# A change to a kernel

A Trainium2 kernel in raw Bass. Each change is traced through the code before it is run; then its result is given, and at the end why.

## The inputs

From the reference program:

~~~python
kernel_name = 'mk_recurrent_d1_jaxref_r8_f99f9f'
_drawn_inputs = setup_inputs
def setup_inputs(seed: int=0):
    np.random.seed(seed)
    _w = jnp.asarray
    def _L0_attn_setup():
        import jax, jax.numpy as jnp
        import numpy as np
        B, S, E, H = (2, 256, 256, 16)
        D = E // H
        ROPE_BASE = 10000.0
        def rotate_half(x):
            x1 = x[..., ::2]
            x2 = x[..., 1::2]
            return jnp.stack((-x2, x1), axis=-1).reshape(x.shape[:-1] + (x.shape[-1],))
        def rope_cos_sin(seq_len, head_dim, start_pos=0):
            inv_freq = 1.0 / ROPE_BASE ** (jnp.arange(0, head_dim, 2, dtype=jnp.float32) / head_dim)
            positions = jnp.arange(start_pos, start_pos + seq_len, dtype=jnp.float32)
            freqs = jnp.outer(positions, inv_freq)
            emb = jnp.concatenate([freqs, freqs], axis=-1)
            return (emb[None, None].astype(jnp.float32), emb)
        key = jax.random.key(seed)
        k1, k2, k3 = jax.random.split(key, 3)
        x = jax.random.normal(k1, (B, S, E), dtype=jnp.float32)
        Wqkv = jax.random.normal(k2, (3 * E, E), dtype=jnp.float32) * E ** (-0.5)
        Wout = jax.random.normal(k3, (E, E), dtype=jnp.float32) * E ** (-0.5)
        return {'x': x, 'Wqkv': Wqkv, 'Wout': Wout}
    _L0_attn_in = _L0_attn_setup()
    def _L0_ffn_setup():
        import jax, jax.numpy as jnp
        import numpy as np
        NUM_ACT = 2
        key = jax.random.key(seed)
        k1, k2, k3, k4, k5 = jax.random.split(key, 5)
        B, S, D, I, E = (4, 64, 256, 512, 8)
        x = jax.random.normal(k1, (B, S, D), dtype=jnp.float32)
        gate_w = jax.random.normal(k2, (E, D), dtype=jnp.float32) * 0.02
        w1 = jax.random.normal(k3, (E, I, D), dtype=jnp.float32) * 0.02
        w2 = jax.random.normal(k4, (E, D, I), dtype=jnp.float32) * 0.02
        w3 = jax.random.normal(k5, (E, I, D), dtype=jnp.float32) * 0.02
        return {'x': x, 'gate_w': gate_w, 'w1': w1, 'w2': w2, 'w3': w3}
    _L0_ffn_in = _L0_ffn_setup()
    _d = {'L0_attn_x': _L0_attn_in['x'], 'L0_attn_Wqkv': _L0_attn_in['Wqkv'], 'L0_attn_Wout': _L0_attn_in['Wout'], 'L0_ffn_gate_w': _L0_ffn_in['gate_w'], 'L0_ffn_w1': _L0_ffn_in['w1'], 'L0_ffn_w2': _L0_ffn_in['w2'], 'L0_ffn_w3': _L0_ffn_in['w3']}
    _x0 = _d['L0_attn_x']
    _d['L0_attn_x'] = jax.random.normal(jax.random.fold_in(jax.random.key(seed), 1), (4, 1024, 256), dtype=_x0.dtype)
    del _x0
    return _d
def setup_inputs(seed=0):
    import zlib
    import numpy as np
    out = dict(_drawn_inputs(seed))
    spreads = {}
    factors = {'L0_attn_Wqkv': 8.0,
     'L0_attn_Wout': 8.0,
     'L0_ffn_gate_w': 8.0,
     'L0_ffn_w1': 8.0,
     'L0_ffn_w2': 8.0,
     'L0_ffn_w3': 8.0}
    for name, (base, spread) in spreads.items():
        noise = np.random.default_rng([zlib.crc32(name.encode()), seed]).standard_normal(out[name].shape)
        drawn = base * np.exp(spread * noise) if base else spread * noise
        out[name] = jnp.asarray(drawn.astype(out[name].dtype))
    for name, factor in factors.items():
        out[name] = (out[name] * factor).astype(out[name].dtype)
    return out
~~~

## The kernel

This version passes the check below. Parts that the changes do not touch are left out, as marked.

~~~python
import concourse.bass as bass
from concourse import mybir
from contextlib import ExitStack
import numpy as np
F32 = mybir.dt.float32
F16 = mybir.dt.float16
BF16 = mybir.dt.bfloat16
I32 = mybir.dt.int32
U32 = mybir.dt.uint32
ALU = mybir.AluOpType
ACT = mybir.ActivationFunctionType
AX = mybir.AxisListType.X
ABSMAX = bass.bass_isa.ReduceOp.absmax
P = 128
B, S, D = 4, 1024, 256
T = B * S
NT = T // P
H = 16
HD = D // H
E = 8
NI = 512
QG = 3 * D + E
CLEARED = 10
# ... lines 24 to 26 left out
    def __init__(self, loop, at):
        self.loop, self.at = loop, at
    def __sub__(self, k):
        return type(self)(self.loop, self.at - k)
    def times(self, k, plus=0):
        return self.share(1, k, plus)
    def share(self, n, k, plus=0):
        rest = self.at // n * k + plus
        return rest if self.loop is None else self.loop * (self.STRIDE // n * k) + rest
    def quarters(self, k, plus=0):
        return self.share(4, k, plus)
    def eighths(self, k, plus=0):
# ... lines 39 to 41 left out
def project(nc, bank, x, wqg, rope_cos, rope_sin, ident_h, ident32_h, masks_h, qT_d, kT_d, v_d, ident, ident_f, masks, xall, xhl, logits,
            pow2, xg_d, ranks_h, small_h, rank_f, small, token_ids, xhl_id):
    with ExitStack() as ctx:
        def sb(name, shape, dt):
            return ctx.enter_context(nc.sbuf_tensor(name, shape, dt))
        def sem(name):
            return ctx.enter_context(nc.semaphore(name))
# ... lines 49 to 99 left out
        def _(sp):
# ... lines 101 to 115 left out
            def passed(n):
                if n.loop is not None:
                    sp.sem_inc(s["sp_passed"], 1)
            def step(n, u):
                tv, tq = n - ROPE, n - STORE
                row, pair, clear = tv.times(P), (tq - 1).times(P), n.quarters(CLEARED * P)
                if n.loop is not None:
                    row, pair, clear = sp.snap(row), sp.snap(pair), sp.snap(clear)
# ... lines 124 to 161 left out
            def step(n, u):
                t, b, v = n - ROPE, (u - ROPE) % 2, (u - ROPE) % 4
                if live(t):
                    pool.wait_ge(s["rope_done"], t.times(2, 2))
                    after(pool, s["qk_lo"], t.times(2, -6))
                    pool.tensor_tensor(qk[:, v], by_cos[:, b], by_sin[:, b], ALU.add).then_inc(s["qk_done"], 1)
                if live(n):
                    pool.wait_ge(s["hi_done"], n.times(1, 1))
                    pool.tensor_tensor(xhl[:, n.times(1), D:2 * D], xn[:, u % 2], xhl[:, n.times(1), 0:D], ALU.subtract).then_inc(s["lo_done"], 1)
# ... lines 171 to 212 left out
        def _(dve):
# ... lines 214 to 254 left out
            def step(n, u):
# ... lines 256 to 259 left out
                if live(t):
                    dve.wait_ge(s["qk_hi"], t.times(2, 2))
                    for (aug, part, o) in ((qaug, 2, 0), (kaug, 1, D)):
                        dve.tensor_tensor(aug[:, b, :, part, :], qk[:, v, o:o + D].rearrange("p (h d) -> p h d", d=HD), aug[:, b, :, 0, :],
                                          ALU.subtract).then_inc(s["qk_lo"], 1)
                t, b = n - ROPE, (u - ROPE) % 2
                if live(t):
# ... lines 267 to 270 left out
                    dve.tensor_tensor(by_cos[:, b].rearrange("p (h d) -> p h d", d=HD), src, cs, ALU.mult).then_inc(s["rope_done"], 1)
                    sn = sin_sb[:, t.times(1), :].rearrange("p (o d e) -> p o d e", o=1, e=2).broadcast_to([P, 2 * H, HD // 2, 2])
                    rot = ps_qk[b][:].rearrange("p (h d e) -> p h d e", d=HD // 2, e=2)[:, :, :, ::-1]
                    dve.tensor_tensor(by_sin[:, b].rearrange("p (h d e) -> p h d e", d=HD // 2, e=2), rot, sn, ALU.mult).then_inc(s["rope_done"], 1)
                t, c, h = n - STORE, ((u - STORE) % 4) // 2, ((u - STORE) % 2) * P
                if live(t):
                    dve.wait_ge(s["aug_done"], t.times(1, 1))
                    dve.wait_ge(s["k_out%d" % c], t.quarters(16, 16))
                    dve.tensor_copy(kst[:, c, :, h:h + P], ps_tk[:].bitcast(F16).rearrange("p (h t) -> p h t", h=8)).then_inc(s["k_evac"], 1)
# ... lines 280 to 288 left out
        def _(pe):
            pe.wait_ge(s["weight_done"], 8)
            pe.wait_ge(s["const_in"], 80)
            def step(n, u):
                t, b = n - TURN, (u - TURN) % 2
                if live(t):
                    pe.wait_ge(s["lo_done"], t.times(1, 1))
                    after(pe, s["xT_done"], t.times(1, -1))
                    for c in range(4):
                        m = pe.matmul(ps_x[b][:, 0:256].bitcast(F16)[:, c * P:(c + 1) * P], xhl[:, t.times(1), c * P:(c + 1) * P], ident[:],
                                      is_transpose=True, start=True, stop=True)
                    m.then_inc(s["xtr_done"], 1)
                t, b = n - PRODUCT, (u - PRODUCT) % 2
                if live(t):
# ... lines 303 to 306 left out
                    for k in range(2):
                        for m_, (xo, w) in enumerate(terms):
                            first, last = k == 0 and m_ == 0, k == 1 and m_ == 2
# ... lines 310 to 313 left out
                if live(t):
# ... lines 315 to 317 left out
                    for aug, ps in ((qaug, ps_tq), (kaug, ps_tk)):
                        for c in range(8):
                            m = pe.matmul(ps[:].bitcast(F16)[:, c * P:(c + 1) * P], aug[:, b, 2 * c:2 * c + 2].rearrange("p h e d -> p (h e d)"), ident[:],
                                          is_transpose=True, start=True, stop=True)
                    m.then_inc(s["aug_done"], 1)
            pipeline(pe, step)
# ... lines 324 to 354 stand in the diff
        w = S - P * j
        if w > 512:
            units += [(j, [h], c, w // 2) for c in (0, w // 2) for h in range(GH)]
        elif w > 256:
            units += [(j, [h], 0, w) for h in range(GH)]
        else:
            units += [(j, [h, h + 2], 0, w) for h in range(2)]
    assert all(h % 2 == n % 2 for n, u in enumerate(units) for h in u[1])
# ... lines 363 to 384 stand in the diff
    for e in seq:
        if e[0] in "MST":
            slots[e[:2]] = n % RING
            n += 1
    seq = [e for e in seq if e[0] not in "MT" or (next_max if e[2] == 1 else after_next)]
    return seq, slots
def last_unit(j):
    return max(n for n in range(NU) if UNITS[n][0] == j)
assert NU == 44 and LEAD % 2 == 1
SEQ, SLOT = order(True, True)
BEFORE_LAST_SEQ, _ = order(True, False)
LAST_SEQ, _ = order(False, False)
def previous(seq, before, at):
    slot = SLOT[seq[at][:2]]
    for back, events in ((0, seq[:at]), (1, before)):
        for f in reversed(events):
            if f[0] in "MST" and SLOT[f[:2]] == slot:
                return f, back
NBLK = 39
SLOT_BLOCK = 2 * P
SLOTS = NBLK * SLOT_BLOCK
# ... lines 406 to 412 stand in the diff
    with ExitStack() as ctx:
        def sb(name, shape, dt):
            return ctx.enter_context(nc.sbuf_tensor(name, shape, dt))
        def sem(name):
            return ctx.enter_context(nc.semaphore("at_" + name))
        kT = [sb(f"kT{n}", [P, 2, S], F16) for n in range(3)]
        qz = [sb(f"qz{n}", [P, 2, S], F16) for n in range(3)]
# ... lines 420 to 437 stand in the diff
        rank_w = sb("rank_w", [P, 2, P], BF16)
        per_token = sb("per_token", [P, 8, NT], F32)
        both = sb("both", [P, NT, E], BF16)
        ones_f = sb("ones_f", [P, NBLK], F32)
        per_expert = sb("per_expert", [P, 4, E], F32)
        blocks_i = sb("blocks_i", [P, 2, E], I32)
        per_block = sb("per_block", [P, 2, NBLK], F32)
        logit_scale = sb("logit_scale", [P, 1], F32)
        load = [sem(f"load{n}") for n in range(3)]
        rows_in = [sem(f"rows_in{n}") for n in range(3)]
# ... lines 448 to 458 stand in the diff
        scales = sb("scales", [P, 3], F32)
        score_scale, value_scale = scales[:, 1:2], scales[:, 2:3]
        def row_group(h):
            return slice(64 * (h % 2), 64 * (h % 2) + 64)
        def place(h):
            return h % 2 * 2 + h // 2
        pv = (bank[6], bank[7])
# ... lines 466 to 539 stand in the diff
        @block.gpsimd
        def _(pool):
            pool.memset(ones[:], 1.0).then_inc(zeroed, 1)
# ... lines 543 to 549 stand in the diff
            for k in range(2):
                if k == 1:
                    pool.wait_ge(scattered, 16 * NT)
                    pool.tensor_scalar(xhl_id, xhl_id, float(T), None, ALU.add).then_inc(ids_moved, 1)
                    pool.wait_ge(ids_moved, 1)
                for t in range(NT):
# ... lines 556 to 606 stand in the diff
                j, heads, k0, w = UNITS[k]
                i, half = NB - 1 - j, int(k0 > 0)
# ... lines 609 to 664 stand in the diff
                count = [0]
                incl = sel[:, 3].rearrange("p t e -> p (t e)").rearrange("p (e t) -> p e t", e=E)
                ge = sel[:, 0:2].rearrange("p k t e -> p (k t e)")[:, 0:NBLK * E].rearrange("p (b e) -> p b e", e=E)
# ... lines 668 to 712 left out
                link(dve.tensor_reduce(per_block[:, 0], ge, AX, ALU.add))
                link(dve.tensor_scalar(per_block[:, 1], per_block[:, 0], E - 1.0, None, ALU.min))
                link(dve.tensor_copy(expert_of[:], per_block[:, 1]))
            dve.tensor_scalar(scales[:, 0:1], pow2[:, 0:1], 2.0 ** -8, None, ALU.mult).then_inc(scaled, 1)
            dve.wait_ge(scaled, 1)
            dve.tensor_scalar(scales[:, 1:2], scales[:, 0:1], pow2[:, 0:1], None, ALU.mult).then_inc(scaled, 1)
            dve.tensor_scalar(scales[:, 2:3], pow2[:, 0:1], 2.0 ** -25, None, ALU.mult).then_inc(scaled, 1)
# ... lines 720 to 750 stand in the diff
            STEPS = [(n, step) for n in range(2) for step in range(3)]
            def maxima(k, b, n, step):
                j, heads, k0, w = UNITS[k]
                i, ps = NB - 1 - j, bank[SLOT["M", k]]
                masked, last = k0 + w == S - P * j, n == len(heads) - 1
# ... lines 756 to 767 left out
            def scores(k, b, n, step):
                j, heads, q0, w = UNITS[k]
                ps = bank[SLOT["S", k]]
                masked, last = q0 == 0, n == len(heads) - 1
# ... lines 772 to 782 left out
                if last and step == (2 if masked else 0):
                    m.then_inc(s_ready, 1)
            def maxima_ahead(first, b, before):
                for k in range(0, first, 2):
                    for m in range(k, min(k + 2, first)):
                        earlier = [n for n in range(m) if SLOT["M", n] == SLOT["M", m]]
                        if earlier:
                            pe.wait_ge(m_taken, before + earlier[-1] + 1)
# ... lines 791 to 793 left out
            def values(j, piece, b):
                a, z = pieces(j)[piece]
                for lo in range(a - a % 512, z, 512):
                    c, q0, q1 = lo // 512, max(a, lo), min(z, lo + 512)
                    for h in range(GH):
                        m = pe.matmul(pv[c][32 * h:32 * h + 32, q0 - lo:q1 - lo], vt[b][:, j, h, :], probs[j % 2][:, h, q0 - P * j:q1 - P * j],
                                      start=(j == 0), stop=(j == 4 * c + 3))
                if z == S:
                    m.then_inc(v_done, 1)
            def turn_outputs(n):
                pe.wait_ge(o_copied, n)
                for i in range(NB):
# ... lines 806 to 814 stand in the diff
            pe.matmul(bank[7][:, 0:NT * E], rank_w[:, 1, :], both[:].rearrange("p t e -> p (t e)"), start=True, stop=True).then_inc(ranked, 1)
            pe.wait_ge(routed, ROUTED)
            pe.wait_ge(zeroed, 1)
            for c in range(2):
                m = pe.matmul(pv[c], ones[:, 0:P], ones[:], start=True, stop=c == 0)
            m.then_inc(v_done, NB - 2)
            pe.wait_ge(load[0], 48)
            pe.wait_ge(zeroed, 4)
            maxima_ahead(NU, 0, 0)
            pe.wait_ge(m_taken, NU)
            turn_maxima(1)
            pe.wait_ge(rows_copied, 1)
# ... lines 827 to 872 stand in the diff
            turn_outputs(GROUPS + 1)
class Half:
    def __init__(self, loop, at):
        self.loop, self.at = loop, at
    def __sub__(self, k):
        return Half(self.loop, self.at - k)
    def times(self, k, plus=0):
        return self.at * k + plus if self.loop is None else self.loop * (2 * k) + (self.at * k + plus)
    def halves(self, k, plus=0):
        n = self.at // 2 * k + plus
        return n if self.loop is None else self.loop * k + n
def experts(nc, psum, w_all, escale, expert_of, ident, xg_d, y_d, spare_rows, x, xs, late_in):
    with ExitStack() as ctx:
        def sb(name, shape, dt):
            return ctx.enter_context(nc.sbuf_tensor(name, shape, dt))
        def sem(name):
            return ctx.enter_context(nc.semaphore("ex_" + name))
# ... lines 890 to 900 left out
        x_in = [sem(f"x_in{n}") for n in range(2)]
        y_out = [sem(f"y_out{n}") for n in range(2)]
        x_turned, xT_done, up_done, silu_done, h_done, hi_done, lo_done, down_done, y_done, spare_in, ids_seen, ids_taken, passed_, passed2 = (
            sem(n) for n in "x_turned xT_done up_done silu_done h_done hi_done lo_done down_done y_done spare_in ids_seen ids_taken passed passed2".split())
# ... lines 905 to 911 left out
        def walk(eng, step):
            for n in range(PEELED):
                step(Half(None, n), n % 2)
            with eng.Fori(0, (NBLK - PEELED) // 2) as i:
                for u in range(2):
                    step(Half(i, PEELED + u), (PEELED + u) % 2)
            for n in range(NBLK, NBLK + 2):
                step(Half(None, n), n % 2)
        def live(n):
            return n.loop is not None or 0 <= n.at < NBLK
        def after(eng, signal, n):
            if not isinstance(n, int) or n > 0:
                eng.wait_ge(signal, n)
        @block.sync
        def _(sp):
            def passed(n):
                if n.loop is not None:
                    sp.sem_inc(passed_, 1)
            def step(n, u):
                if n.loop is None and n.at == 0:
                    sp.dma_start(spare[:], spare_rows).then_inc(spare_in, 16)
                ahead = n.times(B2) if n.loop is None else sp.snap(n.times(B2))
                if live(n):
                    after(sp, x_turned, n.times(1, -1))
                    after(sp, ids_taken, n.times(1, -1))
                    passed(n)
                    sp.dma_start(xg[:, u], xg_d[bass.ds(ahead, B2), :].rearrange("(r p) c -> p r c", p=P)).then_inc(x_in[u], 16)
                if n.loop is None and 1 <= n.at <= 4:
                    a, z = (n.at - 1) * NT // 4, n.at * NT // 4
                    sp.dma_start(xs[:, a:z], x[a * P:z * P, :].rearrange("(t p) d -> p t d", p=P)).then_inc(late_in, 16)
# ... lines 942 to 945 left out
            def step(n, u):
                t = n - 2
                if live(t):
                    pool.wait_ge(ids_taken, t.times(1, 1))
                    pool.wait_ge(y_done, t.times(1, 1))
                    if t.loop is not None:
                        pool.sem_inc(passed2, 1)
                    for r in range(2):
                        pool.indirect_dma_start(out=y_d, out_offset=bass.IndirectOffsetOnAxis(ap=row_of[:, u, r:r + 1], axis=0),
                                                in_=ysb[:, u, r], in_offset=None).then_inc(y_out[u], 16)
# ... lines 956 to 987 left out
        def _(dve):
            dve.wait_ge(spare_in, 16)
            def step(n, u):
                t, b = n - 1, (u - 1) % 2
                if live(t):
                    for half in range(2):
# ... lines 994 to 999 left out
                        if half == 0:
                            dve.wait_ge(x_in[b], t.halves(16, 16))
                            after(dve, y_out[b], t.halves(32))
                            rows = xg[:, b].bitcast(I32)[:, :, D]
# ... lines 1004 to 1046 left out
def ending(nc, psum, xs, o_d, y, y_d, woutt, out, ident_f, gates):
    with ExitStack() as ctx:
        def sb(name, shape, dt):
            return ctx.enter_context(nc.sbuf_tensor(name, shape, dt))
        def sem(name):
            return ctx.enter_context(nc.semaphore("en_" + name))
# ... lines 1053 to 1070 left out
        def walk(eng, step):
            for n in range(4):
                step(Count(None, n), n)
            with eng.Fori(0, (PAIRS - 4) // 4) as i:
                for u in range(4):
                    step(Count(i, 4 + u), u)
            for n in range(PAIRS, PAIRS + STORE):
                step(Count(None, n), n % 4)
# ... lines 1079 to 1085 left out
            def passed(n):
                if n.loop is not None:
                    sp.sem_inc(passed_, 1)
# ... lines 1089 to 1097 left out
                def rows(of, at):
                    return of[bass.ds(at, 2 * P), :].rearrange("(j p) c -> p j c", p=P)
# ... lines 1100 to 1117 left out
            def step(n, u):
                if live(n):
                    act.wait_ge(o_turned, n.times(1, 1))
                    after(act, s_done, n.times(1, -1))
                    act.activation(oT[:, u % 2].rearrange("p j c t -> p (j c t)"), ps_t[u % 2], ACT.Copy).then_inc(oT_done, 1)
                t, b = n - SILU, (u - SILU) % 2
                if live(t):
                    act.wait_ge(f2_done, t.times(2, 2))
                    after(act, r1_done, t.times(1, -1))
                    act.activation(sg[:, b], f2[:, b], ACT.Silu).then_inc(g_done, 1)
# ... lines 1128 to 1172 left out
def moe_attention_kernel(nc, x, wqkvg, w1t, w3t, w2t, woutt, rope_cos, rope_sin, ident16, ident32, mask_values, ranks_f, small, token_ids, spare_rows, out):
    def scratch(name, shape, dt):
        return nc.dram_tensor(name, shape, dt, kind="Internal").ap()
    qT_d, kT_d = scratch("qT_d", (H // 2, P, T), F16), scratch("kT_d", (H // 2, P, T), F16)
    v_d, o_d = scratch("v_d", (T, 32 * H), F32), scratch("o_d", (T, D), F32)
    xg_d, y_d = scratch("xg_d", (CLEARED * P * NT // 4, XCOLS), F16), scratch("y_d", (1 + 2 * T + 2 * SLOT_BLOCK, D), F32)
    assert SLOTS <= CLEARED * P * NT // 4
    with ExitStack() as ctx:
        def sb(name, shape, dt):
            return ctx.enter_context(nc.sbuf_tensor(name, shape, dt))
        psum = ctx.enter_context(nc.psum_tensor("psum", [P, 8, 512], F32))
        ident, ident_f, masks = sb("ident", [P, P], F16), sb("ident_f", [P, P], F32), sb("masks", [P, 6, P], BF16)
# ... lines 1185 to 1188 left out
        w_all = sb("w_all", [P, E, 2, WCOLS], F16)
# ... lines 1190 to 1193 left out
        bank = [psum[:, n, :] for n in range(8)]
# ... lines 1195 to 1211 left out
        at = r[half * P // 2:(half + 1) * P // 2]
# ... lines 1213 to 1246 left out
~~~

## The check

Each version is built for the chip and then run in the instruction-level simulator with its race detector on. The run must end, and the outputs must be finite and agree with the reference within bounds. A version can fail by a data race, a semaphore race, a deadlock, NaN or inf, wrong values, a read of memory that it has not written, or a refusal by the build. The simulator fills memory that was never written with NaN and refuses most reads of bytes that still belong to an earlier tile.

## Change 1, to the kernel above

~~~diff
--- before.py
+++ after.py
@@ -324,31 +324,6 @@
 GROUPS = 16
 GH = 4
 NB = S // P
-class Group:
-    def __init__(self, loop, at):
-        self.loop, self.at = loop, at
-    def __add__(self, k):
-        return Group(self.loop, self.at + k)
-    def times(self, k, plus=0):
-        return self.at * k + plus if self.loop is None else self.loop * (3 * k) + (self.at * k + plus)
-    def thirds(self, k, plus=0):
-        n = self.at // 3 * k + plus
-        return n if self.loop is None else self.loop * k + n
-class Matrix:
-    def __init__(self, loop, each, at):
-        self.loop, self.each, self.at = loop, each, at
-        self.kind, self.splits = at % 3, at >= 3 * E
-    def __add__(self, k):
-        return Matrix(self.loop, self.each, self.at + k)
-    def times(self, k, plus=0):
-        return self.at * k + plus if self.loop is None else self.loop * (self.each * k) + (self.at * k + plus)
-    def turns(self, k, plus=0):
-        n = self.at // 3 * k + plus
-        return n if self.loop is None else self.loop * (self.each // 3 * k) + n
-    def expert(self, eng):
-        n = self.at // 3 % E
-        return n if self.loop is None else eng.snap((self.loop * (self.each // 3) + self.at // 3) % E)
-SLOTS_OF = {4: (6, 16, 26, 36), 2: (10, 28), 3: (8, 20, 32)}
 def width_units():
     units = []
     for j in range(NB):
@@ -363,22 +338,23 @@
     return units
 UNITS = width_units()
 NU = len(UNITS)
-LEAD = 11
+LEAD = 19
+ROWS_AT = 4
 RING = 6
 def pieces(j):
     cuts = [c for c in (256, 512, 768) if c - P * j > P and (j > 0 or c == 512)] + [S]
     return list(zip([P * j] + cuts[:-1], cuts))
 def order(next_max, after_next):
-    then = {1: (NB - 2, 0), 3: (NB - 1, 0), 13: (0, 0), 15: (0, 1), 17: (1, 0), 19: (1, 1), 21: (1, 2), 25: (2, 0), 27: (2, 1), 29: (2, 2),
-            33: (3, 0), 34: (3, 1), 37: (4, 0), 38: (4, 1), 41: (5, 0)}
+    then = {1: (NB - 2, 0), 3: (NB - 1, 0), 14: (0, 0), 16: (0, 1), 18: (1, 0), 20: (1, 1), 22: (1, 2), 26: (2, 0), 28: (2, 1), 30: (2, 2),
+            34: (3, 0), 36: (3, 1), 38: (4, 0), 39: (4, 1), 42: (5, 0)}
     assert sorted(then.values()) == [(j, p) for j in range(NB) for p in range(len(pieces(j)))]
     seq = []
     for k in range(NU):
         seq.append(("S", k, 0))
         seq.append(("M", k + LEAD, 1) if k + LEAD < NU else ("M", k + LEAD - NU, 2))
-        if k == 34:
+        if k == NU - LEAD + ROWS_AT:
             seq.append(("T", 0, 1))
-        if k == 9:
+        if k == 8:
             seq.append(("O", 0, 0))
         seq += [("V", *then[k])] if k in then else []
     slots, n = {}, 0
@@ -406,7 +382,8 @@
 WCOLS = 3 * 1024
 BOTH_AT = 12
 EXP_AT = 14
-ALL_SCALES = 9
+SCALES = 8
+SCALES_AT = 9
 ROUTED = 14 + 3 + 1 + 8 + 1 + 6 + 2 + 6
 def attention(nc, psum, qT_d, kT_d, v_d, o_d, ident, ident_f, masks, pow2, w_all, xg_d, wts, escale, xhl, logits, rank_f, small, gates,
               slot_of, expert_of, xhl_id):
@@ -420,18 +397,17 @@
         vt = [sb(f"vt{n}", [P, NB, GH, 32], F32) for n in range(3)]
         probs = [sb(f"probs{n}", [P, GH, S - n * P], F32) for n in range(2)]
         row_max = sb("row_max", [P, 2, GH, NB], F32)
-        neg_max = sb("neg_max", [P, P], F16)
-        max_rows = sb("max_rows", [2 * GH * NB, P], F16)
+        whole = sb("whole", [P, P], F32)
+        max_rows = sb("max_rows", [GH * NB, 2, P], F16)
         oT = sb("oT", [P, S], F32)
         den = sb("den", [P, NB, GH], F32)
-        den_scaled = sb("den_scaled", [P, NB, GH], F32)
         osb_all = sb("osb", [P, 3, NB, GH * HD], F32)
         osb = [osb_all[:, n] for n in range(3)]
         work = osb_all[:].rearrange("p n b d -> p (n b d)")
         sel = work[:, 0:4 * NT * E].rearrange("p (k t e) -> p k t e", k=4, t=NT)
         cnt = work[:, 4 * NT * E:5 * NT * E].rearrange("p (e t) -> p e t", e=E)
         stage = sb("stage", [P, 3, 1024], F32)
-        amax_w = sb("amax_w", [P, 3, E], F32)
+        most = w_all[:].rearrange("p e h w -> p (e h w)")[:, 0:4 * WCOLS].bitcast(F32).rearrange("p (s k n) -> p s k n", s=2, k=3)
         amax_k = sb("amax_k", [P, 2, 3], F32)
         pow2w = sb("pow2w", [P, 3], F32)
         w_scale = sb("w_scale", [P, 3], F32)
@@ -448,11 +424,10 @@
         o_out = [sem(f"o_out{n}") for n in range(3)]
         stage_in = [sem(f"stage_in{n}") for n in range(3)]
         zeroed, scaled, m_ready, m_taken, s_ready, s_taken, v_done = (sem(n) for n in "zeroed scaled m_ready m_taken s_ready s_taken v_done".split())
-        whole_max, neg_hi, neg_lo, turned, rows_copied = (sem(n) for n in "whole_max neg_hi neg_lo turned rows_copied".split())
+        whole_max, turned, rows_hi, rows_copied = (sem(n) for n in "whole_max turned rows_hi rows_copied".split())
         o_copied, o_turned, den_done, o_done = (sem(n) for n in "o_copied o_turned den_done o_done".split())
         ones_set, routed, ranked, exped, scattered, ids_moved = (sem(n) for n in "ones_set routed ranked exped scattered ids_moved".split())
-        ew_max, ew_all, ew_sum, w_hi, w_lo = (sem(n) for n in "ew_max ew_all ew_sum w_hi w_lo".split())
-        sp_passed, act_passed = sem("sp_passed"), sem("act_passed")
+        ew_max, ew_all, ew_sum, w_hi, w_lo, w_scaled = (sem(n) for n in "ew_max ew_all ew_sum w_hi w_lo w_scaled".split())
         bank = [psum[:, n, :] for n in range(8)]
         pv_view = psum[:, 6:8, :].rearrange("p b c -> p (b c)")
         ones = sb("ones", [P, 512], BF16)
@@ -466,74 +441,36 @@
         def unit_view(slot, heads, w):
             return bank[slot][:, 0:len(heads) * w].rearrange("p (h w) -> p h w", w=w)
         block = ctx.enter_context(nc.Block())
-        def walk(eng, step, between=lambda: None):
-            with eng.Fori(0, 2) as i:
-                for u in range(3):
-                    step(Group(i, u), u, True, True, [Matrix(i, 12, 4 * u + n) for n in range(4)])
-            between()
-            with eng.Fori(0, 2) as i:
-                for u in range(3):
-                    step(Group(i, 6 + u), u, True, True, [Matrix(i, 6, 3 * E + 2 * u + n) for n in range(2)])
-            for n in range(12, GROUPS):
-                step(Group(None, n), n % 3, n + 1 < GROUPS, n + 2 < GROUPS, [Matrix(None, 0, 3 * E + 12 + 3 * (n - 12) + k) for k in range(3)])
         @block.sync
         def _(sp):
-            def fetch(g, u):
-                if g.loop is None:
-                    b, pair = g.at // 4, g.at % 4 * 2
-                else:
-                    n = sp.snap(g.times(1))
-                    b, pair = sp.snap(n // 4), sp.snap(n % 4 * 2)
-                return b, pair
-            def start(b, pair, u):
-                cols = bass.ds(b * S, S)
-                sp.dma_start(kT[u][:], kT_d[bass.ds(pair, 2), :, cols].rearrange("r p t -> p r t")).then_inc(load[u], 16)
-                sp.dma_start(qz[u][:], qT_d[bass.ds(pair, 2), :, cols].rearrange("r p t -> p r t")).then_inc(load[u], 16)
-                sp.dma_start(vt[u][:], v_d[cols, bass.ds(pair * 64, GH * 32)].rearrange("(n p) d -> p n (d)", p=P)).then_inc(load[u], 16)
-            def rows(g, u):
+            def start(g):
+                pair, cols = g % 4 * 2, slice(g // 4 * S, g // 4 * S + S)
+                sp.dma_start(kT[g % 3][:], kT_d[pair:pair + 2, :, cols].rearrange("r p t -> p r t")).then_inc(load[g % 3], 16)
+                sp.dma_start(qz[g % 3][:], qT_d[pair:pair + 2, :, cols].rearrange("r p t -> p r t")).then_inc(load[g % 3], 16)
+                sp.dma_start(vt[g % 3][:], v_d[cols, pair * 64:pair * 64 + GH * 32].rearrange("(n p) d -> p n (d)", p=P)).then_inc(load[g % 3], 16)
+            def rows(g):
+                sp.wait_ge(rows_copied, g + 1)
                 for k in range(2):
-                    for part in range(2):
-                        r, n = 48 + 64 * k + part, (2 * k + part) * 2 * NB
-                        sp.dma_start(qz[u][r:r + 1, :, :], max_rows[n:n + 2 * NB, :]).then_inc(rows_in[u], 16)
-            def passed(g):
-                if g.loop is not None:
-                    sp.sem_inc(sp_passed, 1)
-            for n in range(3):
-                b, pair = fetch(Group(None, n), n)
-                start(b, pair, n)
+                    r, n = 48 + 64 * k, k * 2 * NB
+                    sp.dma_start(qz[g % 3][r:r + 2, :, :], max_rows[n:n + 2 * NB, :, :].rearrange("n a t -> a n t")).then_inc(rows_in[g % 3], 16)
+            def store(g):
+                pair, rows_of = g % 4 * 2, slice(g // 4 * S, g // 4 * S + S)
+                sp.wait_ge(o_done, g + 2)
+                sp.dma_start(o_d[rows_of, pair * 2 * HD:pair * 2 * HD + GH * HD].rearrange("(n p) d -> p n d", p=P), osb[g % 3]).then_inc(o_out[g % 3], 16)
+            for g in range(3):
+                start(g)
             for n in range(3):
                 sp.sem_inc(o_out[n], 32 if n == 2 else 16)
-            sp.wait_ge(rows_copied, 1)
-            rows(Group(None, 0), 0)
-            def step(g, u):
-                ahead = None
-                if g.loop is not None or g.at + 3 < GROUPS:
-                    ahead = fetch(g + 3, u)
-                if g.loop is not None or g.at >= 1:
-                    prev = fetch(g + (-1), u)
-                if g.loop is not None or g.at + 1 < GROUPS:
-                    sp.wait_ge(rows_copied, g.times(1, 2))
-                    passed(g)
-                    rows(g + 1, (u + 1) % 3)
-                if g.loop is not None or g.at >= 1:
-                    sp.wait_ge(o_done, g.times(1, 1))
-                    passed(g)
-                    store(prev, (u - 1) % 3)
-                if ahead is not None:
-                    sp.wait_ge(v_done, g.times(NB, 2 * NB))
-                    passed(g)
-                    start(*ahead, u)
-            def store(at, u):
-                b, pair = at
-                sp.dma_start(o_d[bass.ds(b * S, S), bass.ds(pair * 2 * HD, GH * HD)].rearrange("(n p) d -> p n d", p=P), osb[u]).then_inc(o_out[u], 16)
-            step(Group(None, 0), 0)
-            with sp.Fori(0, 4) as i:
-                for u in (1, 2, 3):
-                    step(Group(i, u), u % 3)
-            for n in (13, 14, 15):
-                step(Group(None, n), n % 3)
-            sp.wait_ge(o_done, GROUPS + 1)
-            store(fetch(Group(None, 15), 0), 0)
+            rows(0)
+            for g in range(GROUPS):
+                if g + 1 < GROUPS:
+                    rows(g + 1)
+                if g >= 1:
+                    store(g - 1)
+                if g + 3 < GROUPS:
+                    sp.wait_ge(v_done, NB * (g + 2))
+                    start(g + 3)
+            store(GROUPS - 1)
             sp.wait_ge(o_out[0], 16 * 7)
             sp.wait_ge(o_out[1], 16 * 6)
             sp.wait_ge(o_out[2], 16 * 7)
@@ -543,7 +480,7 @@
             pool.memset(row_max[:, 1], -3e38).then_inc(ones_set, 1)
             pool.memset(ones_f[:], 1.0).then_inc(ones_set, 1)
             pool.tensor_copy(rank_w[:], rank_f[:]).then_inc(ones_set, 1)
-            pool.memset(neg_max[:, P // 2:P], 0.0).then_inc(zeroed, 1)
+            pool.memset(whole[:, GH * NB:P], 0.0).then_inc(zeroed, 1)
             pool.memset(probs[0][:, :, 0:2 * P], 0.0).then_inc(zeroed, 1)
             pool.memset(probs[1][:, :, 0:P], 0.0).then_inc(zeroed, 1)
             pool.wait_ge(routed, ROUTED)
@@ -556,51 +493,66 @@
                     pool.indirect_dma_start(out=xg_d, out_offset=bass.IndirectOffsetOnAxis(ap=slot_of[:, k, t:t + 1], axis=0),
                                             in_=xhl[:, t, :], in_offset=None).then_inc(scattered, 16)
             pool.wait_ge(scattered, 16 * 2 * NT)
-            pool.wait_ge(ew_all, 1)
+            def fetch(m):
+                kind, c = m % 3, 4 if m % 3 == 2 else 2
+                pool.dma_start(stage[:, kind].rearrange("p (c n) -> p c n", c=c),
+                               wts[kind][m // 3 % E:m // 3 % E + 1].rearrange("e (c p) n -> p (e c) n", p=P)).then_inc(stage_in[kind], 16)
+            pool.memset(most[:], 0.0).then_inc(ew_max, 1)
+            for m in range(2):
+                fetch(m)
+            for m in range(3 * E):
+                pool.wait_ge(ew_max, 1 + 2 * m)
+                fetch(m + 2)
+                pool.wait_ge(stage_in[m % 3], 16 * (m // 3 + 1))
+                for side, pick in enumerate((ALU.max, ALU.min)):
+                    pool.tensor_tensor(most[:, side, m % 3], most[:, side, m % 3], stage[:, m % 3], pick).then_inc(ew_max, 1)
+            done = 1 + 2 * 3 * E
+            pool.wait_ge(ew_max, done)
+            pool.tensor_scalar(most[:, 1], most[:, 1], -1.0, None, ALU.mult).then_inc(ew_max, 1)
+            pool.wait_ge(ew_max, done + 1)
+            pool.tensor_tensor(most[:, 0], most[:, 0], most[:, 1], ALU.max).then_inc(ew_max, 1)
+            width, done = 1024, done + 2
+            while width > 1:
+                width //= 2
+                pool.wait_ge(ew_max, done)
+                to = most[:, 0, :, 0:width] if width > 1 else amax_k[:, 0].rearrange("p (k o) -> p k o", o=1)
+                pool.tensor_tensor(to, most[:, 0, :, 0:width], most[:, 0, :, width:2 * width], ALU.max).then_inc(ew_max, 1)
+                done += 1
+            pool.wait_ge(ew_max, done)
             pool.partition_all_reduce(amax_k[:, 1], amax_k[:, 0], P, ABSMAX).then_inc(ew_sum, 1)
+            pool.wait_ge(ew_all, SCALES)
+            for m in range(3 * E):
+                kind, e, at = m % 3, m // 3, slice(m % 3 * 1024, m % 3 * 1024 + 1024)
+                if m >= 1:
+                    pool.wait_ge(w_lo, m)
+                if 3 * E + m + 2 < 6 * E:
+                    fetch(3 * E + m + 2)
+                pool.wait_ge(stage_in[kind], 16 * (E + e + 1))
+                pool.tensor_scalar(stage[:, kind], stage[:, kind], w_scale[:, kind:kind + 1], None, ALU.mult).then_inc(w_scaled, 1)
+                pool.wait_ge(w_scaled, m + 1)
+                pool.tensor_copy(w_all[:, e, 0, at], stage[:, kind]).then_inc(w_hi, 1)
+                pool.wait_ge(w_hi, m + 1)
+                pool.tensor_tensor(w_all[:, e, 1, at], stage[:, kind], w_all[:, e, 0, at], ALU.subtract).then_inc(w_lo, 1)
+            pool.wait_ge(w_lo, 3 * E)
         @block.scalar
         def _(act):
             act.wait_ge(routed, EXP_AT)
             act.activation(per_token[:, 5], per_token[:, 4], ACT.Exp, scale=logit_scale[:]).then_inc(exped, 1)
             act.sem_inc(s_taken, NU)
             act.wait_ge(scaled, 3)
-            def take_outputs(g, n):
+            def take_outputs(n):
                 act.wait_ge(v_done, n)
                 act.activation(oT[:], pv_view, ACT.Copy).then_inc(o_copied, 1)
-            def load_stage(m):
-                kind, c = m.kind, 4 if m.kind == 2 else 2
-                if m.loop is not None:
-                    act.sem_inc(act_passed, 1)
-                act.dma_start(stage[:, kind].rearrange("p (c n) -> p c n", c=c),
-                              wts[kind][bass.ds(m.expert(act), 1)].rearrange("e (c p) n -> p (e c) n", p=P)).then_inc(stage_in[kind], 16)
-            def matrix(m):
-                act.wait_ge(w_lo if m.splits else ew_max, m.times(1, 1 - (3 * E if m.splits else 0)))
-                if m.loop is not None or m.at + 2 < 6 * E:
-                    load_stage(m + 2)
-                if m.splits:
-                    act.wait_ge(stage_in[m.kind], m.turns(16, 16))
-                    act.activation(w_all[:, m.expert(act), 0, m.kind * 1024:(m.kind + 1) * 1024], stage[:, m.kind], ACT.Copy,
-                                   scale=w_scale[:, m.kind:m.kind + 1]).then_inc(w_hi, 1)
-            def between():
-                act.wait_ge(ew_all, ALL_SCALES)
-                act.wait_ge(scattered, 16 * 2 * NT)
-            act.sem_inc(ew_max, 1)
-            act.sem_inc(w_lo, 1)
-            for n in range(2):
-                load_stage(Matrix(None, 0, n))
-            def step(g, u, next_max, after_next, matrices):
+            for g in range(GROUPS):
                 for k, (j, heads, q0, w) in enumerate(UNITS):
-                    if k in SLOTS_OF[len(matrices)]:
-                        matrix(matrices[SLOTS_OF[len(matrices)].index(k)])
-                    if k == 5:
-                        take_outputs(g, g.times(NB, NB))
+                    if k == 4:
+                        take_outputs(NB * (g + 1))
                     if k == 0 or UNITS[k - 1][0] != j:
-                        act.wait_ge(v_done, g.times(NB, NB + j - 1))
-                    act.wait_ge(s_ready, g.times(NU, k + 1))
+                        act.wait_ge(v_done, NB * (g + 1) + j - 1)
+                    act.wait_ge(s_ready, NU * g + k + 1)
                     act.activation(probs[j % 2][:, heads[0]:heads[-1] + 1:2, q0:q0 + w], unit_view(SLOT["S", k], heads, w), ACT.Exp,
                                    scale=score_scale).then_inc(s_taken, 1)
-            walk(act, step, between)
-            take_outputs(None, NB * (GROUPS + 1))
+            take_outputs(NB * (GROUPS + 1))
         @block.vector
         def _(dve):
             def maxima(k, n):
@@ -609,56 +561,38 @@
                 dve.wait_ge(m_ready, n)
                 view = unit_view(SLOT["M", k], heads, w)
                 dve.tensor_reduce(row_max[:, half, place(heads[0]):place(heads[-1]) + 1, i], view, AX, ALU.max).then_inc(m_taken, 1)
-            def negate(n, last):
+            def join(n, last):
                 dve.wait_ge(m_taken, last)
-                dve.tensor_tensor(row_max[:, 0], row_max[:, 0], row_max[:, 1], ALU.max).then_inc(whole_max, 1)
-                dve.wait_ge(whole_max, n)
-                parts = neg_max[:, 0:P // 2].rearrange("p (k a m) -> p a k m", k=2, a=2)
-                maxs = row_max[:, 0].rearrange("p (k j) n -> p k (j n)", k=2)
-                dve.tensor_scalar(parts[:, 0], maxs, -2.0 ** -15, None, ALU.mult).then_inc(neg_hi, 1)
-                dve.wait_ge(neg_hi, n)
-                dve.scalar_tensor_tensor(out=parts[:, 1], in0=maxs, scalar=-2.0 ** -15, in1=parts[:, 0],
-                                         op0=ALU.mult, op1=ALU.subtract).then_inc(neg_lo, 1)
-                dve.wait_ge(neg_lo, n)
+                dve.tensor_reduce(whole[:, 0:GH * NB], row_max[:].rearrange("p a h n -> p (h n) a"), AX, ALU.max).then_inc(whole_max, 1)
             def copy_rows(n):
                 dve.wait_ge(turned, n)
-                dve.tensor_copy(max_rows[:], bank[SLOT["T", 0]][0:64, 0:64].bitcast(F16)).then_inc(rows_copied, 1)
+                turned_rows = bank[SLOT["T", 0]][0:GH * NB, 0:P]
+                dve.tensor_scalar(max_rows[:, 0], turned_rows, -2.0 ** -15, None, ALU.mult).then_inc(rows_hi, 1)
+                dve.wait_ge(rows_hi, n)
+                dve.scalar_tensor_tensor(out=max_rows[:, 1], in0=turned_rows, scalar=-2.0 ** -15, in1=max_rows[:, 0],
+                                         op0=ALU.mult, op1=ALU.subtract).then_inc(rows_copied, 1)
             def normalise(u, n, stored):
                 dve.wait_ge(o_turned, n)
                 both = pv_view.rearrange("p (n h d) -> p n h d", n=NB, h=GH)
                 dve.reciprocal(den[:], both[:, :, :, HD]).then_inc(den_done, 1)
-                dve.wait_ge(den_done, n * 2 - 1)
-                dve.tensor_scalar(den_scaled[:], den[:], value_scale, None, ALU.mult).then_inc(den_done, 1)
-                dve.wait_ge(den_done, n * 2)
+                dve.wait_ge(den_done, n)
                 dve.wait_ge(o_out[u], stored)
-                dve.tensor_tensor(osb[u].rearrange("p n (h d) -> p n h d", h=GH), both[:, :, :, 0:HD],
-                                  den_scaled[:].rearrange("p n (h o) -> p n h o", o=1).broadcast_to([P, NB, GH, HD]), ALU.mult).then_inc(o_done, 1)
-            def matrix(m):
-                if m.splits:
-                    e, at = m.expert(dve), slice(m.kind * 1024, (m.kind + 1) * 1024)
-                    dve.wait_ge(w_hi, m.times(1, 1 - 3 * E))
-                    dve.scalar_tensor_tensor(out=w_all[:, e, 1, at], in0=stage[:, m.kind], scalar=w_scale[:, m.kind:m.kind + 1],
-                                             in1=w_all[:, e, 0, at], op0=ALU.mult, op1=ALU.subtract).then_inc(w_lo, 1)
-                else:
-                    dve.wait_ge(stage_in[m.kind], m.turns(16, 16))
-                    dve.tensor_reduce(amax_w[:, m.kind, bass.ds(m.expert(dve), 1)], stage[:, m.kind], AX, ALU.max,
-                                      apply_absolute_value=True).then_inc(ew_max, 1)
-            def largest_of_all():
-                dve.wait_ge(ew_max, 3 * E + 1)
-                dve.tensor_reduce(amax_k[:, 0], amax_w[:], AX, ALU.max).then_inc(ew_all, 1)
+                dve.scalar_tensor_tensor(out=osb[u].rearrange("p n (h d) -> p n h d", h=GH), in0=both[:, :, :, 0:HD], scalar=value_scale,
+                                         in1=den[:].rearrange("p n (h o) -> p n h o", o=1).broadcast_to([P, NB, GH, HD]),
+                                         op0=ALU.mult, op1=ALU.mult).then_inc(o_done, 1)
             def scale_weights():
                 dve.wait_ge(ew_sum, 1)
                 dve.tensor_scalar(amax_k[:, 0], amax_k[:, 1], 2.0 ** -60, None, ALU.max).then_inc(ew_all, 1)
+                dve.wait_ge(ew_all, 1)
+                dve.tensor_scalar(pow2w[:].bitcast(U32), amax_k[:, 0].bitcast(U32), 0x7F800000, None, ALU.bitwise_and).then_inc(ew_all, 1)
                 dve.wait_ge(ew_all, 2)
-                dve.tensor_scalar(pow2w[:].bitcast(U32), amax_k[:, 0].bitcast(U32), 0x7F800000, None, ALU.bitwise_and).then_inc(ew_all, 1)
-                dve.wait_ge(ew_all, 3)
                 dve.reciprocal(w_scale[:], pow2w[:]).then_inc(ew_all, 1)
                 dve.tensor_scalar(escale[:, 0:1], pow2w[:, 0:1], 2.0 ** -25, None, ALU.mult).then_inc(ew_all, 1)
                 dve.tensor_scalar(escale[:, 3:4], pow2w[:, 0:1], pow2w[:, 1:2], 2.0 ** -11, ALU.mult, ALU.mult).then_inc(ew_all, 1)
-                dve.wait_ge(ew_all, 6)
+                dve.wait_ge(ew_all, 5)
                 dve.tensor_scalar(escale[:, 1:2], w_scale[:, 0:1], 2.0 ** -28, None, ALU.mult).then_inc(ew_all, 1)
                 dve.tensor_scalar(escale[:, 2:3], escale[:, 3:4], pow2w[:, 2:3], None, ALU.mult).then_inc(ew_all, 1)
-                dve.wait_ge(ew_all, 8)
+                dve.wait_ge(ew_all, 7)
                 dve.tensor_scalar(w_scale[:], w_scale[:], 2.0 ** 14, None, ALU.mult).then_inc(ew_all, 1)
             def route():
                 dve.wait_ge(ones_set, 3)
@@ -720,31 +654,27 @@
             route()
             for k in range(NU):
                 maxima(k, k + 1)
-            negate(1, NU)
+            join(1, NU)
             copy_rows(1)
             for k in range(LEAD):
                 maxima(k, NU + k + 1)
-            def between():
-                largest_of_all()
-                scale_weights()
-            def step(g, u, next_max, after_next, matrices):
+            for g in range(GROUPS):
+                next_max, after_next = g + 1 < GROUPS, g + 2 < GROUPS
+                if g == SCALES_AT:
+                    scale_weights()
                 for k in range(LEAD, NU):
                     if next_max:
-                        maxima(k, g.times(NU, NU + k + 1))
-                    for n, place_ in enumerate(SLOTS_OF[len(matrices)]):
-                        if k == place_ + (10 if matrices[0].splits else 5):
-                            matrix(matrices[n])
+                        maxima(k, NU * (g + 1) + k + 1)
                     if k == LEAD + 9:
-                        normalise((u - 1) % 3, g.times(1, 1), g.thirds(16, 16))
+                        normalise((g - 1) % 3, g + 1, 16 * (g // 3 + 1))
                 if next_max:
-                    negate(g.times(1, 2), g.times(NU, 2 * NU))
+                    join(g + 2, NU * (g + 2))
                 for k in range(LEAD):
                     if after_next:
-                        maxima(k, g.times(NU, 2 * NU + k + 1))
-                    if k == 1 and next_max:
-                        dve.wait_ge(rows_in[u], g.thirds(64, 64))
-                        copy_rows(g.times(1, 2))
-            walk(dve, step, between)
+                        maxima(k, NU * (g + 2) + k + 1)
+                    if k == ROWS_AT and next_max:
+                        dve.wait_ge(rows_in[g % 3], 32 * (g // 3 + 1))
+                        copy_rows(g + 2)
             normalise(0, GROUPS + 1, 16 * 6)
         @block.tensor
         def _(pe):
@@ -806,9 +736,8 @@
                     m = pe.transpose(pv[i // 4][:, (i % 4) * P:(i % 4 + 1) * P], oT[:, i * P:(i + 1) * P], ident_f[:])
                 m.then_inc(o_turned, 1)
             def turn_maxima(n):
-                pe.wait_ge(neg_lo, n)
-                pe.matmul(bank[SLOT["T", 0]][:, 0:64].bitcast(F16), neg_max[:], ident[:],
-                          is_transpose=True, start=True, stop=True).then_inc(turned, 1)
+                pe.wait_ge(whole_max, n)
+                pe.transpose(bank[SLOT["T", 0]][:, 0:P], whole[:], ident_f[:]).then_inc(turned, 1)
             pe.wait_ge(ones_set, 3)
             pe.wait_ge(routed, BOTH_AT)
             pe.matmul(bank[6][:, 0:NT * E], rank_w[:, 0, :], both[:].rearrange("p t e -> p (t e)"), start=True, stop=True)
@@ -827,46 +756,46 @@
             pe.wait_ge(load[1], 48)
             maxima_ahead(LEAD, 1, NU)
             pe.wait_ge(load[2], 48)
-            def step(g, u, next_max, after_next, matrices):
+            for g in range(GROUPS):
+                next_max, after_next, u = g + 1 < GROUPS, g + 2 < GROUPS, g % 3
                 seq = SEQ if after_next else BEFORE_LAST_SEQ if next_max else LAST_SEQ
                 before = SEQ if next_max else BEFORE_LAST_SEQ
                 def slot_free(at):
                     (pk, pn, px), back = previous(seq, before, at)
                     if pk == "M":
-                        pe.wait_ge(m_taken, g.times(NU, NU * (px - back) + pn + 1))
+                        pe.wait_ge(m_taken, NU * (g + px - back) + pn + 1)
                     elif pk == "S":
-                        pe.wait_ge(s_taken, g.times(NU, NU * (1 - back) + pn + 1))
+                        pe.wait_ge(s_taken, NU * (g + 1 - back) + pn + 1)
                     else:
-                        pe.wait_ge(rows_copied, g.times(1, 2 - back))
+                        pe.wait_ge(rows_copied, g + 2 - back)
                 for at, (kind, k, x) in enumerate(seq):
                     if kind == "S":
                         beside = seq[at + 1] if seq[at + 1:] and seq[at + 1][0] == "M" else None
                         slot_free(at)
                         if k == 0:
-                            pe.wait_ge(rows_in[u], g.thirds(64, 64))
+                            pe.wait_ge(rows_in[u], 32 * (g // 3 + 1))
                         if beside:
                             slot_free(at + 1)
                             if beside[1] == 0:
-                                pe.wait_ge(load[(u + beside[2]) % 3], (g + beside[2]).thirds(48, 48))
+                                pe.wait_ge(load[(g + beside[2]) % 3], 48 * ((g + beside[2]) // 3 + 1))
                         for n, step in STEPS:
                             scores(k, u, n, step)
                             if beside:
-                                maxima(beside[1], (u + beside[2]) % 3, n, step)
+                                maxima(beside[1], (g + beside[2]) % 3, n, step)
                     elif kind == "T":
                         slot_free(at)
-                        turn_maxima(g.times(1, 2))
+                        turn_maxima(g + 2)
                     elif kind == "O":
-                        turn_outputs(g.times(1, 1))
+                        turn_outputs(g + 1)
                     elif kind == "V" and k >= NB - 2:
-                        pe.wait_ge(s_taken, g.times(NU, last_unit(k) + 1))
-                        values(k, x, (u - 1) % 3)
+                        pe.wait_ge(s_taken, NU * g + last_unit(k) + 1)
+                        values(k, x, (g - 1) % 3)
                     elif kind == "V":
                         if k == 0 and x == 0:
-                            pe.wait_ge(o_done, g.times(1, 1))
+                            pe.wait_ge(o_done, g + 1)
                         if x == 0:
-                            pe.wait_ge(s_taken, g.times(NU, NU + last_unit(k) + 1))
+                            pe.wait_ge(s_taken, NU * (g + 1) + last_unit(k) + 1)
                         values(k, x, u)
-            walk(pe, step)
             for j in (NB - 2, NB - 1):
                 pe.wait_ge(s_taken, NU * GROUPS + last_unit(j) + 1)
                 values(j, 0, (GROUPS - 1) % 3)
~~~

### Trace

1. Hunks in order.
   - `Group`, `Matrix` and `SLOTS_OF` are removed.
   - `LEAD` goes 11 to 19, `ROWS_AT` = 4, and `then`, the T position and the O position move.
   - `ALL_SCALES` 9 becomes `SCALES` 8, with `SCALES_AT` 9.
   - `neg_max`, `den_scaled` and `amax_w` go. `whole` comes, `max_rows` becomes [32, 2, 128], and `most` views `w_all`.
   - The semaphores `neg_hi`, `neg_lo`, `sp_passed` and `act_passed` go; `rows_hi` and `w_scaled` come.
   - SP is unrolled, with two row DMAs per group instead of four.
   - Pool takes the weight fetches, the maxima and the splitting. ACT loses the fetches and its part of the splitting.
   - DVE gets `join`, a new `copy_rows` and a fused `normalise`. PE transposes `whole`.

2. Does `most` fit? `0:4 * WCOLS` is 12288 fp16 values, which is 6144 fp32 = 2*3*1024. It covers experts 0 and 1. Pool writes `w_all` as weights only after `wait_ge(ew_all, SCALES)`. That follows `ew_sum`, which follows the last read of `most`. Pool does both in turn, so the alias is ordered.

3. Maxima pass.
   - The memset gives `ew_max` 1. At m=0: wait 1, fetch(2) into stage 2, wait `stage_in[0]` 16, then two ops bring 3.
   - At m=1: wait 3, then fetch(3) overwrites stage 0, whose two reads are counted in that 3.
   - At m=12: wait 25, and fetch(14) takes stage 2, read by m=11. At m=23: wait 47, and fetch(25) takes stage 1, read by m=22.
   - The end is 49; negation gives 50, the joining max 51, and ten halvings (512 down to 1) give 61. Each halving waits for the one before, across the Q7 cores too.
   - The last writes `amax_k[:, 0]` as [P,3,1], matching its inputs. The larger of max and -min is the absolute maximum, so the zero start does no harm.

4. Splitting pass. Fetches 24 and 25 are the ninth on kinds 0 and 1, and `3 * E + 0 + 2` = 26 is the ninth on kind 2. The wait is 16*(8+0+1)=144. At m=1, `w_lo` 1 precedes fetch(27) into stage 0. At m=21, fetch(47) is the last, and m=23 waits 256 on kind 2. `w_scaled`, `w_hi` and `w_lo` order scaling, rounding and residue. All operands are in SBUF, legal for Pool.

5. `ew_all` now counts max 1, mask 2, reciprocal 3, escale0 4, escale3 5, escale1 6, escale2 7, final scale 8. The waits 1, 2, 5 and 7 precede their readers, and 7 covers the `w_scale` read before its overwrite. Pool's wait of 8 is met at g=9. DVE's `ew_sum` wait depends on Pool only, and Pool does not wait for attention there, so no cycle forms.

6. The units are eight each for j=0..3 (0-31), four each for j=4,5 (32-39) and two each for j=6,7 (40-43), so NU=44. Last units are 7, 15, 23, 31, 35, 39, 41, 43. The V events for j=0..5 begin at 14, 18, 26, 34, 38, 42, all after their last S. Unit 16 on ACT needs V0, issued by k=16; unit 36 needs V3, issued at 36; unit 42 needs V5, issued at 42. None makes PE wait for a unit that ACT holds back behind that same V.

7. Ring. M0 comes at k=25 at event 51 (slot 3), T at event 60 (slot 0), and S30 at 61. The total is 89, so event 88 has slot 4. S0 in slot 0 finds event 84, M16, and at g=0 it waits `m_taken` NU+17, which DVE reaches in the initial `LEAD` maxima. T needs slot 0, last used at event 54 by S27, and waits for that S. DVE then takes M0..M4 and copies rows, while PE has already issued M4 before T. LEAD 19 is odd, so the row groups of paired S and M differ.

8. Outputs. V7 is issued at k=3, ACT takes the outputs at k=4, and PE turns them at k=8. DVE normalises after M28, which PE issues at k=9. V0 at k=14 waits `o_done`. At g=3, `o_out[2]` needs 32 and the preset is 32; at g=6 it needs 48, preset plus the store of group 2. The final 96 on `o_out[0]` is one preset plus groups 0,3,6,9,12. `den` reuse is ordered through `o_done` and the next `o_turned`.

9. SP. start(g+3) waits `v_done` NB*(g+2), met at k=3 of iteration g+1. The first M that needs it is at k=25. rows(g) sends two DMAs, 32 per turn, agreeing with `32 * (g // 3 + 1)` on both PE and DVE.

10. Is `whole` written? Columns 32 to 127 come from the memset, and PE waits `zeroed` 4, reached by ones, whole and two probs. `join` writes 0:32 from [P,32,2]. The transpose is fp32 into 512 bytes of one bank. `copy_rows` has one PSUM input per instruction, and `rows_hi` orders the high part before the residue.

11. Row order: partition place*8+i, with k*16..k*16+15 for parity k. The source `rearrange("n a t -> a n t")` gives [2,16,128], so row r+a receives (h//2, i, t) by flat reading, as wanted. However, partitions are now in the second dimension of an SBUF source. The Trainium skill's DMA page warns that such a view builds and mis-addresses on the chip, and that some plain transposed forms are refused. The simulator's reading is not shown. This stays open: if it follows the chip, the maxima rows are wrong or out of the tensor.

12. `join` reads `row_max` and, unlike `negate`, ends with no wait. The next `maxima(0)` writes `row_max` after only `m_ready`, which does not depend on `whole_max`. That is a write after a read on one engine. The skill's PSUM page calls the VectorE queue strict FIFO, and its VectorE page describes staleness for read-after-write. The write follows an earlier read in queue order; whether the detector demands a semaphore too is unsettled.

13. `normalise` uses `scalar_tensor_tensor` with three free dimensions. In `in0`, n steps 128 and h 32, so they merge; `osb` is contiguous and `den` merges likewise. Two free dimensions suffice if the builder folds them. Its limit is not shown.

14. Weighing. Counts, ring and schedule close everywhere traced. Three places remain: the row DMA's partition order, the unwaited reuse of `row_max`, and the dimensions of the fused multiply. None is certain on the printed lines. The riskiest new access is the `max_rows` source, closed only by the flat reading and by `rows_copied`. A pass is forecast, with moderate confidence.

Verdict before the run: it passes the check (chance of passing: 60 in 100).

### Result

The version was refused by the build.

~~~text
AssertionError: Cannot rearrange SBTensorHandle or PSumTensorHandle across different partitions
  line 1127, in moe_attention_kernel: attention(nc, psum, qT_d, kT_d, v_d, o_d, ident, ident_f, masks, pow2, w_all, xg_d, experts_w, escale, xhl, logits,
  line 444, in attention: @block.sync
  line 464, in _: rows(0)
  line 455, in rows: sp.dma_start(qz[g % 3][r:r + 2, :, :], max_rows[n:n + 2 * NB, :, :].rearrange("n a t -> a n t")).then_inc(rows_in[g % 3], 16)
~~~

## Trying a fix

Step 11 found it: `rearrange("n a t -> a n t")` moves the partitions `n` of `max_rows` out of dim 0, which line 455 refuses. A repair must send each `part` separately, keeping `n` first. Four DMAs then raise each `rows_in` turn to 64, so both waits change.

~~~diff
--- before.py
+++ after.py
@@ -452,6 +452,7 @@
                 sp.wait_ge(rows_copied, g + 1)
                 for k in range(2):
-                    r, n = 48 + 64 * k, k * 2 * NB
-                    sp.dma_start(qz[g % 3][r:r + 2, :, :], max_rows[n:n + 2 * NB, :, :].rearrange("n a t -> a n t")).then_inc(rows_in[g % 3], 16)
+                    for part in range(2):
+                        r, n = 48 + 64 * k + part, k * 2 * NB
+                        sp.dma_start(qz[g % 3][r:r + 1, :, :], max_rows[n:n + 2 * NB, part, :]).then_inc(rows_in[g % 3], 16)
             def store(g):
                 pair, rows_of = g % 4 * 2, slice(g // 4 * S, g // 4 * S + S)
@@ -674,5 +675,5 @@
                         maxima(k, NU * (g + 2) + k + 1)
                     if k == ROWS_AT and next_max:
-                        dve.wait_ge(rows_in[g % 3], 32 * (g // 3 + 1))
+                        dve.wait_ge(rows_in[g % 3], 64 * (g // 3 + 1))
                         copy_rows(g + 2)
             normalise(0, GROUPS + 1, 16 * 6)
@@ -774,5 +775,5 @@
                         slot_free(at)
                         if k == 0:
-                            pe.wait_ge(rows_in[u], 32 * (g // 3 + 1))
+                            pe.wait_ge(rows_in[u], 64 * (g // 3 + 1))
                         if beside:
                             slot_free(at + 1)
~~~

Each source now keeps its 16 partitions in dim 0 and fills one row of `qz` with 16 times 128 values, the shapes the passing version used. Four increments of 16 match the waits of 64 on DVE and PE, so `max_rows` is reused only after all copies. The refusal came early in the build, so later faults may be hidden: the unwaited reuse of `row_max` after `join`, or the fused `normalise`. These hold the chance down. Chance of passing: 66 in 100.

The patched version was refused by the build.

~~~text
AssertionError: tensor_tensor on nc.gpsimd: max with in0 dt.float32, in1 dt.float32 and out dt.float32 has no Pool-engine datapath: with a floating-point out the Pool engine runs only pow, or add, subtract and mult on floating-point inputs (neuron-cc: NCC_IBIR766 "the Pool engine only supports pow/add/subtract/mult for float TensorTensor", or NCC_IXCG966 / NCC_IXCG083 when in0 is a 32- or 64-bit integer); use nc.vector.tensor_tensor
  line 1174, in kernel: moe_attention_kernel(nc, out=out, **args)
  line 1128, in moe_attention_kernel: attention(nc, psum, qT_d, kT_d, v_d, o_d, ident, ident_f, masks, pow2, w_all, xg_d, experts_w, escale, xhl, logits,
  line 478, in attention: @block.gpsimd
  line 509, in _: pool.tensor_tensor(most[:, side, m % 3], most[:, side, m % 3], stage[:, m % 3], pick).then_inc(ew_max, 1)
~~~

### A second try, on top of the first

The row DMA's refusal is gone, and a second fault that it hid now shows. Line 509 runs `ALU.max` on `nc.gpsimd` over fp32 `most` and `stage`. The message allows a floating-point `tensor_tensor` there only pow, add, subtract and mult. Change 1 moved the maxima to Pool; `ALU.min`, the joining max and the ten halvings are the same slip. DVE must take the maxima again, while Pool keeps fetching and splitting. With one `ew_max` count per matrix, `fetch(m + 2)` reuses the stage of matrix m-1 and needs `ew_max` m. After 24 matrices DVE's last reduction makes 25, which Pool awaits. `most` shrinks to one value per matrix. The patch also closes step 12's open place: `join` waits for its own read of `row_max`, as `negate` did.

~~~diff
--- before.py
+++ after.py
@@ -408,5 +408,5 @@
         cnt = work[:, 4 * NT * E:5 * NT * E].rearrange("p (e t) -> p e t", e=E)
         stage = sb("stage", [P, 3, 1024], F32)
-        most = w_all[:].rearrange("p e h w -> p (e h w)")[:, 0:4 * WCOLS].bitcast(F32).rearrange("p (s k n) -> p s k n", s=2, k=3)
+        most = w_all[:].rearrange("p e h w -> p (e h w)")[:, 0:6 * E].bitcast(F32).rearrange("p (k e) -> p k e", k=3)
         amax_k = sb("amax_k", [P, 2, 3], F32)
         pow2w = sb("pow2w", [P, 3], F32)
@@ -499,26 +499,11 @@
                 pool.dma_start(stage[:, kind].rearrange("p (c n) -> p c n", c=c),
                                wts[kind][m // 3 % E:m // 3 % E + 1].rearrange("e (c p) n -> p (e c) n", p=P)).then_inc(stage_in[kind], 16)
-            pool.memset(most[:], 0.0).then_inc(ew_max, 1)
             for m in range(2):
                 fetch(m)
             for m in range(3 * E):
-                pool.wait_ge(ew_max, 1 + 2 * m)
+                if m >= 1:
+                    pool.wait_ge(ew_max, m)
                 fetch(m + 2)
-                pool.wait_ge(stage_in[m % 3], 16 * (m // 3 + 1))
-                for side, pick in enumerate((ALU.max, ALU.min)):
-                    pool.tensor_tensor(most[:, side, m % 3], most[:, side, m % 3], stage[:, m % 3], pick).then_inc(ew_max, 1)
-            done = 1 + 2 * 3 * E
-            pool.wait_ge(ew_max, done)
-            pool.tensor_scalar(most[:, 1], most[:, 1], -1.0, None, ALU.mult).then_inc(ew_max, 1)
-            pool.wait_ge(ew_max, done + 1)
-            pool.tensor_tensor(most[:, 0], most[:, 0], most[:, 1], ALU.max).then_inc(ew_max, 1)
-            width, done = 1024, done + 2
-            while width > 1:
-                width //= 2
-                pool.wait_ge(ew_max, done)
-                to = most[:, 0, :, 0:width] if width > 1 else amax_k[:, 0].rearrange("p (k o) -> p k o", o=1)
-                pool.tensor_tensor(to, most[:, 0, :, 0:width], most[:, 0, :, width:2 * width], ALU.max).then_inc(ew_max, 1)
-                done += 1
-            pool.wait_ge(ew_max, done)
+            pool.wait_ge(ew_max, 3 * E + 1)
             pool.partition_all_reduce(amax_k[:, 1], amax_k[:, 0], P, ABSMAX).then_inc(ew_sum, 1)
             pool.wait_ge(ew_all, SCALES)
@@ -566,4 +551,5 @@
                 dve.wait_ge(m_taken, last)
                 dve.tensor_reduce(whole[:, 0:GH * NB], row_max[:].rearrange("p a h n -> p (h n) a"), AX, ALU.max).then_inc(whole_max, 1)
+                dve.wait_ge(whole_max, n)
             def copy_rows(n):
                 dve.wait_ge(turned, n)
@@ -582,4 +568,10 @@
                                          in1=den[:].rearrange("p n (h o) -> p n h o", o=1).broadcast_to([P, NB, GH, HD]),
                                          op0=ALU.mult, op1=ALU.mult).then_inc(o_done, 1)
+            def largest(e, kind):
+                dve.wait_ge(stage_in[kind], 16 * (e + 1))
+                dve.tensor_reduce(most[:, kind, e:e + 1], stage[:, kind], AX, ALU.max, apply_absolute_value=True).then_inc(ew_max, 1)
+            def largest_of_all():
+                dve.wait_ge(ew_max, 3 * E)
+                dve.tensor_reduce(amax_k[:, 0], most, AX, ALU.max).then_inc(ew_max, 1)
             def scale_weights():
                 dve.wait_ge(ew_sum, 1)
@@ -662,4 +654,6 @@
             for g in range(GROUPS):
                 next_max, after_next = g + 1 < GROUPS, g + 2 < GROUPS
+                if g == E:
+                    largest_of_all()
                 if g == SCALES_AT:
                     scale_weights()
@@ -667,4 +661,6 @@
                     if next_max:
                         maxima(k, NU * (g + 1) + k + 1)
+                    if g < E and k in (20, 28, 36):
+                        largest(g, (k - 20) // 8)
                     if k == LEAD + 9:
                         normalise((g - 1) % 3, g + 1, 16 * (g // 3 + 1))
~~~

Groups 0 to 7 reduce three matrices each, so `ew_max` reaches 24 before group 8 and 25 in it. Pool's fetches depend on earlier DVE work only, so no cycle forms. The 24 values of `most` are written after `scattered` through `stage_in`, and read before `w_all` takes weights. Pool keeps multiply, copy and subtract. The blocks of DVE and PE have not yet been built, so the fused `normalise` or a ring wait may still fail. Chance of passing: 68 in 100.

The patched version passed the check.

The run confirms both cures for the check; the patched version was not run on a chip. Each view keeps its partitions first, and the maxima run on DVE. The wait added to `join` was not tested alone. Given up: Pool's share of the maxima, and the two row DMAs a group, which are four again; both were part of the change. "DVE must take" is stronger than shown: the message only recommends `nc.vector.tensor_tensor`. "Earlier DVE work only" is false: the fetches also follow Pool's wait on `scattered`.

## Why change 1 failed

One form of operand and one kind of operation that the builder refuses stood in the change. For the first, the Trainium skill's DMA page gives the rule: a DMA takes the partition of an SBUF operand from dim 0 alone. It describes a view that steps whole partitions in a later dim as building and mis-addressing, with the plain transposed form refused by neuron-cc; here the build stopped at the `rearrange` itself. Before the change each row DMA sliced whole partitions and left their order alone.

The second rule is in the build's message, which names neuron-cc's errors for it: with a floating-point output, Pool's `tensor_tensor` runs only pow, or add, subtract and mult on floating-point inputs. Pool has the product, the copy and the difference that splitting needs, but no `tensor_tensor` maximum or minimum on fp32. Before the change DVE found each matrix's maximum with `tensor_reduce` and `apply_absolute_value=True`, and Pool's only maximum was the `partition_all_reduce` with `ABSMAX`, which stays. The build traces the SP block before Pool's, and the first refusal therefore hid the second.

On a chip. The build refuses this version, so no program exists and nothing reaches a chip.

The trace in hindsight. Step 11 reached the line of the first refusal and said that some transposed forms are refused. It then treated the matter mainly as one of the simulator's reading, and step 14 forecast a pass. That the view would build was assumed. The shape [16, 2, 128] turned to [2, 16, 128], beside the rule on dim 0, showed the trouble before the run. The replaced code pointed the same way: it took `max_rows[n:n + 2 * NB, :]` in four DMAs without a rearrange.

Step 3 counted the maxima on Pool and proved their order and their arithmetic, but did not ask whether Pool has the operation. Step 14's "Three places remain" is therefore false: the maxima on Pool were a fourth. Step 4 called the splitting legal because its operands are in SBUF; that conclusion held, but the place of the operands does not settle which operations an engine runs.

Step 12 left open the reuse of `row_max` after `join`. The patched version waits there; whether the absence of that wait would have failed the check was not run. Step 13's doubt is settled for this check: the patched version keeps the fused multiply of `normalise`, and it built and passed. The maxima counts of step 3 and the 32 per turn of step 9 agree with the changed code, but the repair replaced them.

To carry over. When a change to a raw Bass kernel adds a `rearrange` to a view of an SBUF or PSUM tensor, write out the shape before and after: if the partition dimension leaves position 0, count the version as failing, since this builder refuses it. The DRAM side of a DMA is free of this rule, as `kT_d` with `rearrange("r p t -> p r t")` shows. When work moves to another engine, check each operation and dtype against what that engine runs, as well as the memory and the counts.
